# A change to a kernel

A Trainium2 kernel in raw Bass. Each change is traced through the code before it is run; then its result is given, and at the end why.

## The inputs

From the reference program:

~~~python
kernel_name = 'mk_metaformer_d1_conv_nchw128_r2_fd9990'
~~~

The reference program's inputs, by name, type and shape:

~~~text
x: float32 [16, 64, 36, 100]
L0_conv_w_d: float32 [64, 64, 1, 9]
L0_conv_w_u: float32 [64, 64, 1, 9]
L0_conv_w_r: float32 [64, 64, 9, 1]
L0_conv_w_l: float32 [64, 64, 9, 1]
L0_ffn_router_w: float32 [64, 8]
L0_ffn_router_b: float32 [8]
L0_ffn_expert_w: float32 [8, 64, 64]
L0_ffn_expert_b: float32 [8, 64]
~~~

## The kernel

This version passes the check below. Parts that the changes do not touch are left out, as marked.

~~~python
from contextlib import ExitStack
import concourse.bass as bass
from concourse import mybir
F32 = mybir.dt.float32
F32R = mybir.dt.float32r
ALU = mybir.AluOpType
ACT = mybir.ActivationFunctionType
AX = mybir.AxisListType
def metaformer_kernel(nc, x, x_col, w_d, w_u, w_r, w_l, router_w, router_b, expert_w, expert_b, out):
    HP, P, G, W, BG = out.shape
    B, C, H = G * BG, P // 2, 2 * HP
    E = expert_w.shape[0]
# ... lines 13 to 15 left out
    REG = B * W
    NV, NH = BG * WP, HP * BG
    CH = 4
    NC = REG // CH
    TN = 128
# ... lines 21 to 26 stand in the diff
        def sb(name, shape, dt=F32):
            return ctx.enter_context(nc.sbuf_tensor(name, shape, dt))
        def sem(name):
            return ctx.enter_context(nc.semaphore(name))
        act_buf = sb("act_buf", [P, HP * REG])
        rows = act_buf[:, :].rearrange("p (h g n) -> p h g n", h=H, g=G)
        cols = act_buf[:, :].rearrange("p (j g w b) -> p j g w b", j=HP, g=G, w=W)
        x_in = sb("x_in", [P, 2, CH, NC])
        COLS = 5
# ... lines 36 to 42 stand in the diff
        tok = parts[:, :].rearrange("p (s l n) -> p s l n", s=2, l=2)
        NSM = NG * E
        scratch = sb("scratch", [P, 2 * E * P + 6 * NSM])
        raw_w = scratch[:, 0:2 * nwv].rearrange("p (k s m) -> p k s m", k=2, s=SH)
        new_row = scratch[:, 0:2 * 2 * G * NV].rearrange("p (a q g n) -> p a q g n", a=2, q=2, g=G)
# ... lines 48 to 59 stand in the diff
        kbuf = sb("kbuf", [P, G, HP, BG])
        sq = sb("sq", [P, 2, NC])
        lnv = sb("lnv", [P, 2, NC])
# ... lines 63 to 69 stand in the diff
        rank_w = sb("rank_w", [P, NG, E])
# ... lines 71 to 77 stand in the diff
        CONV = [0, 1]
# ... lines 79 to 88 stand in the diff
        SEQ = 2 * TILES
        QUAD = 4
# ... lines 91 to 96 stand in the diff
        def stage(slot, p):
            return gated[stage_of(TILES * slot + p)]
# ... lines 99 to 104 stand in the diff
        SMN = 17
        GAP_STEP = 8
# ... lines 107 to 113 stand in the diff
        s_wcol = sem("s_wcol")
        s_eraw = sem("s_eraw")
        s_x = [[sem(f"s_x{slot}{g}") for g in range(G)] for slot in range(2)]
        s_id0 = sem("s_id0")
# ... lines 118 to 122 left out
        s_em = sem("s_em")
# ... lines 124 to 137 left out
        s_new = [sem(f"s_new{g}") for g in range(G)]
        s_trv = sem("s_trv")
        s_tra = sem("s_tra")
        s_k = [sem(f"s_k{g}") for g in range(G)]
# ... lines 142 to 156 stand in the diff
        s_g = sem("s_g")
        s_ga = sem("s_ga")
        s_ps = sem("s_ps")
        s_y = sem("s_y")
# ... lines 161 to 163 left out
        def halves(slot):
            return x_in[:, slot].rearrange("p (g a) n -> p g (a n)", g=G)
        @block.sync
        def _(sp):
# ... lines 168 to 175 left out
            for q in range(2):
                half = slice(q * C, (q + 1) * C)
                sp.dma_start(ew[half, 0:E * C].rearrange("p (e c) -> p e c", e=E),
                              expert_w.rearrange("e d c -> d e c")).then_inc(s_eraw, 16)
                sp.dma_start(ew[half, E * C:], router_w).then_inc(s_eraw, 16)
            sp.dma_start(eb[:, 0:E * C],
                          expert_b.rearrange("(o e) c -> o (e c)", o=1).broadcast_to([P, E * C])).then_inc(s_eraw, 16)
            sp.dma_start(eb[:, E * C:], router_b.rearrange("(o e) -> o e", o=1).broadcast_to([P, E])).then_inc(s_eraw, 16)
            with sp.Fori(1, HP // 2) as i:
# ... lines 185 to 187 left out
            def load_columns(k, slot):
                sp.dma_start(x_in[:, slot].rearrange("p c n -> p (c n)")[:, 0:COLS * REG * HP // W], x_col[k]).then_inc(s_xc[slot], 16)
# ... lines 190 to 192 left out
            with sp.Fori(1, NBLK // 2) as i:
# ... lines 194 to 197 left out
            def store(j):
                sp.wait_ge(s_o, 2 + GROUPS * (j + 1))
                for g in range(G):
                    sp.dma_start(out[j, :, g], cols[:, j, g]).then_inc(s_out, 16)
# ... lines 202 to 205 left out
        def _(pool):
            nc.gpsimd.memset(ident[:, :], 0.0).then_inc(s_id0, 1)
            pool.wait_ge(s_id0, 1)
            nc.gpsimd.affine_select(out=ident[:, :], in_=ident[:, :], compare_op=ALU.not_equal, fill=1.0,
                                    base=0, pattern=[[-1, P]], channel_multiplier=1).then_inc(s_id, 1)
            zero = eps_c[:, 2:3]
            def split_x(slot, c, n, b):
                m = n - FRONT
                src = x_in[:, slot, c]
                pool.wait_ge(s_d, n - 1)
                nc.gpsimd.tensor_tensor(x_parts[:, b, 0], src, zero.to_broadcast([P, NC]), ALU.add).then_inc(s_xp, 1)
                pool.wait_ge(s_xp, 2 * m + 1)
                nc.gpsimd.tensor_tensor(x_parts[:, b, 1], src, x_parts[:, b, 0].bitcast(F32), ALU.subtract).then_inc(s_xp, 1)
# ... lines 219 to 222 left out
            with pool.Fori(1, HP // 2) as i:
# ... lines 224 to 227 left out
            def copy_back(u, i, slot, w):
                for g in range(G):
                    pool.wait_ge(s_k[g], u + 1)
                    nc.gpsimd.tensor_tensor(cols[:, :, g, w], kbuf[:, g], x_blk[:, slot, i, g], ALU.add).then_inc(s_cb[g], 1)
# ... lines 232 to 237 left out
            with pool.Fori(1, NBLK // 2 - 1) as k:
# ... lines 239 to 242 left out
            for g in range(G):
                t = cols[:, :, g, 0]
                nc.gpsimd.tensor_tensor(t, t, x_blk[:, 1, COLS - 1, g], ALU.add).then_inc(s_cb[g], 1)
            def pair_sums(j, slot, p):
                pool.wait_ge(s_g, TILES * j + p + 1)
                if p in ACT_TILES:
# ... lines 249 to 260 stand in the diff
            nc.scalar.preload_act_table_set("natural_log_exp_and_others")
            def square(n, b):
                act.wait_ge(s_d, n + 1)
                for dst in (sq_parts[:, b, 0], sq[:, b]):
                    act.activation(dst, banks[CEN[b]][:, 0:NC], ACT.Square).then_inc(s_sqa, 1)
            def inv_std(n, b):
                act.wait_ge(s_v, n + 1)
                act.wait_ge(s_xn, n + 1)
                act.activation(lnv[:, b], banks[VAR[b]][:, 0:NC], ACT.Ln, bias=eps_c[:, 0:1]).then_inc(s_ln, 1)
                act.wait_ge(s_ln, n + 1)
                act.activation(rstd[:, b], lnv[:, b], ACT.Exp, scale=-0.5).then_inc(s_r, 1)
            def first_rows(g):
                act.wait_ge(s_row0, 2 * (g + 1))
                act.activation(carry[:, 0, g], rows[:, 0, g], ACT.Copy).then_inc(s_h[g], 1)
            act.wait_ge(s_cst, NCST)
            act.wait_ge(s_wd, 16)
            act.activation(vw[:, 0, 0], raw_w[:, 0], ACT.Copy).then_inc(s_wh, 1)
            def square_front(k):
                act.wait_ge(s_d, k + 1)
                act.activation(early[:, 0, k % 4], banks[CEN0[k % 4]][:, 0:NC], ACT.Square).then_inc(s_sq, 1)
            def inv_std_front(k):
# ... lines 282 to 284 left out
                act.activation(early[:, 1, k % 4], banks[VAR0[k % 2]][:, 0:NC], ACT.Ln, bias=eps_c[:, 0:1]).then_inc(s_ln, 1)
                act.wait_ge(s_ln, k + 1)
                act.activation(early[:, 2, k % 4], early[:, 1, k % 4], ACT.Exp, scale=-0.5).then_inc(s_r, 1)
# ... lines 288 to 297 left out
            def down_round(t, g):
                act.wait_ge(s_new[g], t)
                act.activation(carry[:, 0, g], rows[:, t, g], ACT.Copy).then_inc(s_h[g], 1)
# ... lines 301 to 310 left out
            act.activation(vw[:, 1, 0], raw_w[:, 1], ACT.Copy).then_inc(s_wh, 1)
            with act.Fori(1, (HP - 2) // 2) as i:
# ... lines 313 to 317 left out
            def round_row(t, par, q):
                for g in range(G):
                    act.wait_ge(s_new[g], t)
                    act.activation(carry[:, 0, g], new_row[:, par, q, g], ACT.Copy).then_inc(s_h[g], 1)
            def move_cross(j, par):
                for g in range(G):
                    for q in range(2):
                        dst = cols[q * C:(q + 1) * C, j, g].rearrange("p (w a) b -> p w a b", a=2)[:, :, 1 - q]
                        src = new_row[(1 - q) * C:(2 - q) * C, par, q, g].rearrange("p (w b) -> p w b", b=BG)
                        act.activation(dst, src, ACT.Copy).then_inc(s_tra, 1)
# ... lines 328 to 330 left out
            with act.Fori(0, (HP - 2) // 2) as i:
# ... lines 332 to 339 left out
            move_cross(0, 0)
            def copy_back(u, w):
                for g in range(G):
                    act.wait_ge(s_k[g], u + 1)
# ... lines 344 to 366 stand in the diff
            def gate_odd(j, slot, p):
                n = TILES * j + p
                act.wait_ge(s_sm, SMN * (j + 1))
                if later(n - stage_age(slot, p) + 1):
                    act.wait_ge(s_y, n - stage_age(slot, p) + 1)
                act.wait_ge(s_p, n + 1)
                for e in range(E):
# ... lines 374 to 418 stand in the diff
            nc.vector.memset(lnv[:, 0, 0:1], 0.0).then_inc(s_o, 2)
            nc.vector.memset(lnv[:, 0, 1:2], 0.0).then_inc(s_tra, 1)
            for g in range(G):
                nc.vector.memset(lnv[:, 1, g:g + 1], 0.0).then_inc(s_cb[g], 1)
            for q in range(2):
                for a in range(2):
                    nc.vector.memset(mean_w[q * C:(q + 1) * C, a * C:(a + 1) * C],
                                     1.0 / C if a == q else 0.0).then_inc(s_cst, 1)
            for e in range(E):
                nc.vector.memset(rank_w[:, :, e], float(E - e)).then_inc(s_cst, 1)
            nc.vector.memset(eps_c[:, 0:1], 1.0e-6).then_inc(s_cst, 1)
            nc.vector.memset(eps_c[:, 1:2], 1.0e-5).then_inc(s_cst, 1)
            nc.vector.memset(eps_c[:, 2:3], 0.0).then_inc(s_cst, 1)
            dve.wait_ge(s_id, 1)
            dve.wait_ge(s_cst, 4)
            nc.vector.tensor_tensor(center_w[:, :], ident[:, :], mean_w[:, :], ALU.subtract).then_inc(s_cst, 1)
            dve.wait_ge(s_cst, NCST)
            nc.vector.tensor_copy(mean_r[:, :], mean_w[:, :]).then_inc(s_cr, 1)
            nc.vector.tensor_copy(center_r[:, :], center_w[:, :]).then_inc(s_cr, 1)
            def low_weights(k):
                dve.wait_ge(s_wh, k + 1)
                nc.vector.tensor_tensor(vw[:, k, 1], raw_w[:, k], vw[:, k, 0].bitcast(F32), ALU.subtract).then_inc(s_wv, 1)
            def normalise_row(n, j, c, q, centred, inv):
                g, a = c // 2, c % 2
                half = slice(q * C, (q + 1) * C)
                dve.wait_ge(s_r, n + 1)
                return nc.vector.tensor_tensor(rows[a * C:(a + 1) * C, 2 * j + q, g], centred[half], inv[half], ALU.mult)
            def normalise_rows(n, b, j, c):
                for q in range(2):
                    last = normalise_row(n, j, c, q, banks[CEN[b]][:, 0:NC], rstd[:, b])
                last.then_inc(s_xn, 1)
            def normalise_front(k, q):
                return normalise_row(k, k // CH, k % CH, q, banks[CEN0[k % 4]][:, 0:NC], early[:, 2, k % 4])
            low_weights(0)
            for g in range(G):
# ... lines 454 to 456 left out
                nc.vector.tensor_tensor(carry[:, 1, g], rows[:, 0, g], carry[:, 0, g].bitcast(F32),
                                        ALU.subtract).then_inc(s_l[g], 1)
# ... lines 459 to 463 left out
            def down_step(t, g, between):
                row = rows[:, t, g]
                dve.wait_ge(s_mm[g], t)
                nc.vector.scalar_tensor_tensor(row, banks[CONV[g]][:, 0:NV], 0.0, row, ALU.max, ALU.add).then_inc(s_new[g], 1)
                between()
                dve.wait_ge(s_h[g], t + 1)
                nc.vector.tensor_tensor(carry[:, 1, g], row, carry[:, 0, g].bitcast(F32), ALU.subtract).then_inc(s_l[g], 1)
            def down_pair(i, norm=(0, 1, 2, 3), finish=(0, 1, 2, 3)):
                for m in range(CH):
                    def between():
                        if m in norm:
                            dve.wait_ge(s_sqa, 2 * (CH * i + m + 1))
                            nc.vector.tensor_tensor(sq_parts[:, m % 2, 1], sq[:, m % 2],
                                                    sq_parts[:, m % 2, 0].bitcast(F32), ALU.subtract).then_inc(s_sqb, 1)
# ... lines 478 to 482 left out
                    elif isinstance(i, int) and i == 0:
# ... lines 484 to 486 left out
            down_pair(1)
            low_weights(1)
            dve.wait_ge(s_cmean, 1)
            dve.wait_ge(s_eraw, 6 * 16)
# ... lines 491 to 509 stand in the diff
            down_pair(HP - 2, (0, 1), (0, 1, 2))
            for g in range(G):
                down_step(H - 1, g, lambda: None)
            def up_step(t, h, par, q):
                for g in range(G):
                    dve.wait_ge(s_mm[g], t)
                    nc.vector.scalar_tensor_tensor(new_row[:, par, q, g], banks[CONV[g]][:, 0:NV], 0.0, rows[:, h, g],
                                                   ALU.max, ALU.add).then_inc(s_new[g], 1)
                    dve.wait_ge(s_h[g], t + 1)
                    nc.vector.tensor_tensor(carry[:, 1, g], new_row[:, par, q, g],
                                            carry[:, 0, g].bitcast(F32), ALU.subtract).then_inc(s_l[g], 1)
            def move_same(j, par):
                for g in range(G):
                    for q in range(2):
                        half = slice(q * C, (q + 1) * C)
                        dst = cols[half, j, g].rearrange("p (w a) b -> p w a b", a=2)[:, :, q]
                        src = new_row[half, par, q, g].rearrange("p (w b) -> p w b", b=BG)
                        nc.vector.tensor_copy(dst, src).then_inc(s_trv, 1)
# ... lines 528 to 533 left out
            with dve.Fori(0, (HP - 2) // 2) as i:
# ... lines 535 to 554 left out
            for g in range(G):
                nc.vector.tensor_copy(kbuf[:, g], cols[:, :, g, 0]).then_inc(s_k[g], 1)
            def col_step(u, w):
                for g in range(G):
                    dve.wait_ge(s_hm[g], u)
                    dve.wait_ge(s_cb[g], u)
                    nc.vector.scalar_tensor_tensor(kbuf[:, g], banks[CONV[g]][:, 0:NH].rearrange("p (j b) -> p j b", j=HP), 0.0,
                                                   cols[:, :, g, w], ALU.max, ALU.add).then_inc(s_k[g], 1)
            with dve.Fori(1, W) as u:
                col_step(u, u)
            with dve.Fori(W, 2 * W - 2) as u:
                w = u * -1 + (2 * W - 2)
# ... lines 567 to 582 stand in the diff
            gap, ex, inv = (best[:, k] for k in range(3))
            work = banks[LOG][:, 0:2 * NSM].rearrange("p (k n e) -> p k n e", k=2, e=E)
            small = banks[LOG][:, 2 * NSM:2 * NSM + 3 * NG].rearrange("p (k n) -> p k n", k=3)
            m1, idx, den = (small[:, k] for k in range(3))
# ... lines 587 to 593 stand in the diff
                    lambda: v.tensor_reduce(idx, hit, AX.X, ALU.max),
                    lambda: v.tensor_tensor(first, rank_w[:, :, :], spread(idx), ALU.is_equal),
                    lambda: v.scalar_tensor_tensor(work[:, 1], first, -BIG, work[:, 0], ALU.mult, ALU.add),
                    lambda: v.tensor_reduce(gap, work[:, 1], AX.X, ALU.max),
                    lambda: v.tensor_tensor(work[:, 1], work[:, 1], spread(gap), ALU.subtract),
                    lambda: v.scalar_tensor_tensor(hit, work[:, 1], 0.0, rank_w[:, :, :], ALU.is_equal, ALU.mult),
                    lambda: v.tensor_reduce(idx, hit, AX.X, ALU.max),
                    lambda: v.tensor_tensor(work[:, 0], rank_w[:, :, :], spread(idx), ALU.is_equal),
                    lambda: v.tensor_scalar(den, ex, 1.0, None, ALU.add),
                    lambda: v.reciprocal(inv, den),
                    lambda: v.tensor_tensor(work[:, 1], work[:, 0], spread(ex), ALU.mult),
                    lambda: v.tensor_tensor(work[:, 0], work[:, 1], first, ALU.add),
                    lambda: v.tensor_tensor(gate[slot], work[:, 0], spread(inv), ALU.mult),
                ]
            def softmax(j, slot, at):
                steps = softmax_steps(j, slot)
# ... lines 610 to 616 stand in the diff
                            dve.wait_ge(s_sm, SMN * j + k)
                        steps[k]().then_inc(s_sm, 1)
            def gate_tile(j, slot, p):
                n = TILES * j + p
                if p == 0:
                    dve.wait_ge(s_sm, SMN * (j + 1))
                if later(n - stage_age(slot, p) + 1):
                    dve.wait_ge(s_y, n - stage_age(slot, p) + 1)
                dve.wait_ge(s_p, n + 1)
                qs = 1 if p in ACT_TILES else 2
                src = twin[(TILES * slot + p) % 2][:, 0:qs].rearrange("p q (e c) -> p q e c", e=E)
                scl = gate[slot][:, 2 * p:2 * p + qs].unsqueeze(3).to_broadcast([P, qs, E, C])
                dst = stage(slot, p)[:, :, 0:qs * C].rearrange("p e (q c) -> p q e c", q=qs)
                nc.vector.tensor_tensor(dst, src, scl, ALU.mult).then_inc(s_g, 1)
            def add_out(j, g):
                lo, hi = g * QUAD, min((g + 1) * QUAD, TILES)
                width, off = (QUAD * TN, 0) if hi < TILES else (TAIL, TN - TAIL)
                dst = flat(j)[:, lo * TN:lo * TN + width]
                dve.wait_ge(s_y, TILES * j + hi)
                nc.vector.tensor_tensor(dst, banks[SUM][:, off:off + width], dst, ALU.add).then_inc(s_o, 1)
            def add_behind(j, p):
                for g in range(GROUPS):
                    end = min((g + 1) * QUAD, TILES) - 1 + LAG
                    if end == p:
# ... lines 641 to 675 stand in the diff
        @block.tensor
        def _(pe):
            mm = nc.tensor.matmul
            def center(n, b):
                pe.wait_ge(s_xn, n + 1)
                pe.wait_ge(s_xp, 2 * (n - FRONT + 1))
                for l in range(2):
                    last = mm(banks[CEN[b]][:, 0:NC], center_r[:, :], x_parts[:, b, l], start=l == 0, stop=l == 1)
                last.then_inc(s_d, 1)
            def variance(n, b):
                pe.wait_ge(s_sqb, n - FRONT + 1)
                for l in range(2):
                    last = mm(banks[VAR[b]][:, 0:NC], mean_r[:, :], sq_parts[:, b, l], start=l == 0, stop=l == 1)
                last.then_inc(s_v, 1)
            def row_step(t, k, g, middle=lambda: None):
                acc = banks[CONV[g]]
                def taps(wpart, cpart, first, final):
                    for si, s in enumerate(SHIFTS):
                        lo, hi = max(0, -s) * BG, min(WP, WP - s) * BG
                        last = mm(acc[:, lo:hi], vw[:, k, wpart, si], carry[:, cpart, g, lo + s * BG:hi + s * BG],
                                  start=first and si == 0, stop=final and si == SH - 1)
                    return last
# ... lines 698 to 751 left out
            mm(banks[PREP[0]][:, 0:E * C], mean_w[:, :], ew[:, 0:E * C], start=True, stop=True)
            mm(banks[PREP[1]][:, 0:E], mean_w[:, :], ew[:, E * C:], start=True, stop=True).then_inc(s_cmean, 1)
            with pe.Fori(2, HP - 2) as i:
# ... lines 755 to 759 left out
            with pe.Fori(H, 2 * H - 2) as t:
                for g in range(G):
                    row_step(t, 1, g)
            def col_step(u, k):
                for g in range(G):
                    pe.wait_ge(s_k[g], u)
                    for si, s in enumerate(SHIFTS):
                        lo, hi = max(0, -s), min(HP, HP - s)
                        last = mm(banks[CONV[g]][:, lo * BG:hi * BG], hw[:, k, si],
                                  kbuf[:, g, lo + s:hi + s].rearrange("p j b -> p (j b)"),
                                  start=si == 0, stop=si == SH - 1)
                    last.then_inc(s_hm[g], 1)
            pe.wait_ge(s_wcol, 2 * 16)
            with pe.Fori(1, W) as u:
# ... lines 774 to 808 stand in the diff
                    if p - 2 in ACT_TILES:
                        pe.wait_ge(s_ga, act_gates(j, p - 2))
                elif later(j) and TILES + p - 2 in ACT_TILES:
                    pe.wait_ge(s_ga, act_gates(j - 1, TILES + p - 2))
                for k, (l, b) in enumerate(TERMS):
                    for q in range(2):
                        half = slice(q * C, (q + 1) * C)
                        last = mm(twin[(TILES * slot + p) % 2][:, q, 0:E * C], tok[half, slot, l, span], em[half, b],
                                  start=k == 0, stop=k == len(TERMS) - 1)
                last.then_inc(s_p, 1)
            def sum_experts(j, slot, p):
                n = TILES * j + p
                pe.wait_ge(s_ps, n + 1)
                if p % QUAD == 0:
                    pe.wait_ge(s_o, GROUPS * j + p // QUAD + 2)
                at = (p % QUAD) * TN
                for e in range(E // 2):
# ... lines 826 to 873 stand in the diff
        'L0_ffn_router_w', 'L0_ffn_router_b', 'L0_ffn_expert_w', 'L0_ffn_expert_b']
GROUPS_OF_BATCH = 2
def lay_rows(np, x):
# ... lines 877 to 879 left out
def lay_columns(np, x, cols=5):
    b, c, h, w = x.shape
    v = x[:, :, :, ::-1].reshape(GROUPS_OF_BATCH, b // GROUPS_OF_BATCH, c, h // 2, 2, w // cols, cols).transpose(5, 4, 2, 6, 0, 3, 1)
    return np.ascontiguousarray(v).reshape(w // cols, 2 * c, -1)
def lay_taps(np, w):
# ... lines 885 to 887 left out
    for k, s in enumerate(shifts):
# ... lines 889 to 898 left out
def kernel(**inputs):
# ... lines 900 to 905 left out
    for name in _INS:
# ... lines 907 to 909 left out
        elif name == 'x_col':
# ... lines 911 to 921 left out
~~~

## The check

Each version is built for the chip and then run in the instruction-level simulator with its race detector on. The run must end, and the outputs must be finite and agree with the reference within bounds. A version can fail by a data race, a semaphore race, a deadlock, NaN or inf, wrong values, a read of memory that it has not written, or a refusal by the build. The simulator fills memory that was never written with NaN and refuses most reads of bytes that still belong to an earlier tile. The race detector takes semaphore waits and drains, with what follows from them, as order. Queue order serves between TensorE's matmuls and transposes, except in the row-tile case below; on another engine it does not order a compute instruction's write after an earlier compute instruction's read, whatever the distance. It also counts as data races, when nothing orders them, two engines on one PSUM bank and 32-partition quadrant, reads included; two matmuls from different row tiles of one tiling mode into one bank and quadrant; and two Pool instructions in which different Q7 cores both read or both write the same 16 partitions, the cores being counted from each operand's start partition. A wait on an engine's compute instruction covers its earlier compute instructions. Most reads of SBUF or PSUM bytes last written under another tensor's name are refused, padding included.

## Change 1, to the kernel above

~~~diff
--- before.py
+++ after.py
@@ -21,6 +21,10 @@
     TILES = -(-REG // TN)
     TAIL = REG - (TILES - 1) * TN
     NG = TILES * 2
+    TC = 3
+    NCK = -(-TILES // TC)
+    TOKS = TILES * TN
+    CLW = P + 2 * E
     BIG = 1.0e30
     ctx = ExitStack()
     with ctx:
@@ -36,7 +40,7 @@
         NBLK = W // COLS
         x_blk = x_in[:, :, :, :].rearrange("p s c n -> p s (c n)")[:, :, 0:COLS * REG * HP // W].rearrange(
             "p s (i g j b) -> p s i g j b", i=COLS, g=G, j=HP)
-        parts = sb("parts", [P, 2 * 2 * REG], F32R)
+        parts = sb("parts", [P, 2 * 2 * TOKS], F32R)
         nwv = SH * P
         vw = parts[:, 0:4 * nwv].rearrange("p (k l s m) -> p k l s m", k=2, l=2, s=SH)
         carry = parts[:, 4 * nwv:4 * nwv + 2 * G * NV].rearrange("p (l g n) -> p l g n", l=2, g=G)
@@ -48,12 +52,16 @@
         sm = scratch[:, 2 * E * P:].rearrange("p (k n e) -> p k n e", k=6, e=E)
         logit, hit, first = (sm[:, k] for k in range(3))
         gate = [sm[:, 3], sm[:, 4]]
-        logit_row = scratch[:, 2 * E * P:2 * E * P + NSM].rearrange("p (t n) -> p t n", n=2 * E)
+        raw_logit = sm[:, 5]
+        xt = x_in[:, :, :, :].rearrange("p s c n -> p (s c n)")
+        tl = xt[:, 0:2 * TC * CLW].rearrange("p (b t n) -> p b t n", b=2, t=TC)
+        sqt = xt[:, 2 * TC * CLW:2 * TC * (CLW + P)].rearrange("p (b t n) -> p b t n", b=2, t=TC)
+        stat = sb("stat", [P, 3, 2, 2 * TC])
         late = sb("late", [P, SH * 2 * P])
         hw = late[:, 0:2 * nwv].rearrange("p (k s m) -> p k s m", k=2, s=SH)
         more = sb("more", [P, E * P])
         x_parts = sb("x_parts", [P, 2, 2, NC], F32R)
-        sq_parts = parts[:, 2 * 2 * REG - 2 * 2 * NC:].rearrange("p (b l n) -> p b l n", b=2, l=2)
+        sq_parts = parts[:, 2 * 2 * TOKS - 2 * 2 * NC:].rearrange("p (b l n) -> p b l n", b=2, l=2)
         gated = [scratch[:, 0:E * P], scratch[:, E * P:2 * E * P], late[:, 0:E * P], more[:, :]]
         gated = [g.rearrange("p (e m) -> p e m", e=E) for g in gated]
         early = act_buf[:, (HP - 8) * REG:(HP - 8) * REG + 3 * 4 * NC].rearrange("p (k b n) -> p k b n", k=3, b=4)
@@ -63,7 +71,8 @@
         rstd = sb("rstd", [P, 2, NC])
         ident = sb("ident", [P, P])
         mean_w = sb("mean_w", [P, P])
-        center_w = sb("center_w", [P, P])
+        cl_w = sb("cl_w", [P, CLW])
+        center_w = cl_w[:, 0:P]
         mean_r = sb("mean_r", [P, P], F32R)
         center_r = sb("center_r", [P, P], F32R)
         eps_c = sb("eps_c", [P, 3])
@@ -71,7 +80,6 @@
         ew = sb("ew", [P, E * C + E])
         eb = sb("eb", [P, E * C + E])
         em = sb("em", [P, 2, E * C], F32R)
-        rm = sb("rm", [P, 2, 2, E], F32R)
         best = sb("best", [P, 3, NG])
         twin = [ctx.enter_context(nc.psum_tensor(f"twin{i}", [P, 2, 512], F32)) for i in range(4)]
         banks = [twin[i // 2][:, i % 2] for i in range(8)]
@@ -79,10 +87,10 @@
         CEN, VAR = [2, 3], [4, 5]
         CEN0, VAR0 = [2, 3, 6, 7], [4, 5]
         FRONT = CH + 2
-        TLN = [4, 5]
+        CT, TB = 4, 5
         LOG, SUM = 6, 7
         PREP = [6, 7]
-        FILL_D, FILL_V = [0, 1, 2, 3], [4, 5, 7, 4]
+        FILL_CT, FILL_TB = [4, 0, 1, 2, 3], [5, 7, 5, 7, 5]
         ACT_TILES = (2, 4, 5, 6, 7, 8, 9, 10)
         TERMS = [(0, 0), (0, 1), (1, 0)]
         LAG = 2
@@ -91,6 +99,7 @@
         GROUPS = -(-TILES // QUAD)
         def act_gates(j, p):
             return len(ACT_TILES) * j + sum(a <= p for a in ACT_TILES)
+        bias_row = banks[LOG][:, 2 * NSM + 3 * NG:2 * NSM + 3 * NG + E]
         def stage_of(k):
             k = k % SEQ
             return k % 4 if k < SEQ - 6 else (k - (SEQ - 6)) % 3
@@ -99,6 +108,8 @@
         def stage_age(slot, p):
             k = TILES * slot + p
             return next(d for d in range(1, SEQ) if stage_of(k - d) == stage_of(k))
+        def tiles_of(c):
+            return range(TC * c, min(TC * (c + 1), TILES))
         def later(n):
             return not isinstance(n, int) or n > 0
         NCST = 4 + E + 3 + 1
@@ -107,7 +118,6 @@
         EX_STEP = 12
         STEP_AT = [(7, 0), (7, 1), (7, 2), (8, 0), (8, 1), (8, 2), (9, 0), (9, 1), (9, 2), (10, 0), (10, 1), (10, 2),
                    (11, 0), (11, 1), (11, 2), (12, 0), (12, 1)]
-        LOGITS_AT = (4, 5, 5, 6)
         EXP_TILE = STEP_AT[GAP_STEP - 1][0] + 1
         s_wd = sem("s_wd")
         s_wu = sem("s_wu")
@@ -142,15 +152,16 @@
         s_hm = [sem(f"s_hm{g}") for g in range(G)]
         s_xc = [sem("s_xc0"), sem("s_xc1")]
         s_cb = [sem(f"s_cb{g}") for g in range(G)]
-        s_d2 = sem("s_d2")
+        s_ct = sem("s_ct")
         s_sq2 = sem("s_sq2")
-        s_v2 = sem("s_v2")
+        s_cp = sem("s_cp")
+        s_vr = sem("s_vr")
         s_ln2 = sem("s_ln2")
         s_r2 = sem("s_r2")
         s_xn2 = sem("s_xn2")
+        s_tb = sem("s_tb")
         s_th = sem("s_th")
         s_tl = sem("s_tl")
-        s_lt = sem("s_lt")
         s_sm = sem("s_sm")
         s_ex = sem("s_ex")
         s_p = sem("s_p")
@@ -249,12 +260,32 @@
                     pool.wait_ge(s_ga, act_gates(j, p))
                 buf = stage(slot, p)
                 nc.gpsimd.tensor_tensor(buf[:, 0:4], buf[:, 0:4], buf[:, 4:8], ALU.add).then_inc(s_ps, 1)
-            def region(j, slot):
+            def scale_tokens(j, slot, c):
+                n, b, k = NCK * j + c, (slot + c) % 2, len(tiles_of(c))
+                inv = stat[:, 2, b, 0:2 * k].rearrange("p (t q) -> p t q", q=2).unsqueeze(3)
+                lg = raw_logit[:, 2 * TC * c:2 * TC * c + 2 * k].rearrange("p (t q) e -> p t q e", q=2)
+                xl = tl[:, b, 0:k, P:].rearrange("p t (q e) -> p t q e", q=2)
+                xn = tl[:, b, 0:k, 0:P].rearrange("p t (q c) -> p t q c", q=2)
+                pool.wait_ge(s_cp, n + 1)
+                pool.wait_ge(s_r2, n + 1)
+                if c == 0 and later(j):
+                    pool.wait_ge(s_sm, SMN * (j - 1) + 1)
+                nc.gpsimd.tensor_tensor(lg, xl, inv.to_broadcast([P, k, 2, E]), ALU.mult)
+                nc.gpsimd.tensor_tensor(xn, xn, inv.to_broadcast([P, k, 2, C]), ALU.mult).then_inc(s_xn2, 1)
+            def region(j, slot, now):
                 for p in range(TILES):
+                    if now is not None and 2 <= p < NCK + 2:
+                        scale_tokens(now, 1 - slot, p - 2)
                     pair_sums(j, slot, p)
-            with pool.Fori(0, HP // 2) as i:
-                region(2 * i, 0)
-                region(2 * i + 1, 1)
+            for c in range(NCK):
+                scale_tokens(0, 0, c)
+            region(0, 0, 1)
+            with pool.Fori(1, HP // 2 - 1) as i:
+                region(2 * i - 1, 1, 2 * i)
+                region(2 * i, 0, 2 * i + 1)
+            region(HP - 3, 1, HP - 2)
+            region(HP - 2, 0, HP - 1)
+            region(HP - 1, 1, None)
         @block.scalar
         def _(act):
             act.dma_start(raw_w[:, 0], w_d).then_inc(s_wd, 16)
@@ -344,23 +375,30 @@
                     act.activation(cols[:, :, g, w], kbuf[:, g], ACT.Copy).then_inc(s_cb[g], 1)
             with act.Fori(1, W - 1) as u:
                 copy_back(u, u)
-            def norm_square(j, c, bank=None):
-                act.wait_ge(s_d2, CH * j + c + 1)
-                src = banks[TLN[c % 2] if bank is None else bank]
-                act.activation(sq[:, c % 2], src[:, 0:NC], ACT.Square).then_inc(s_sq2, 1)
-            def norm_std(j, c, bank=None):
-                n = CH * j + c
-                src = banks[TLN[1 - c % 2] if bank is None else bank]
-                act.wait_ge(s_v2, n + 1)
-                act.activation(lnv[:, c % 2], src[:, 0:NC], ACT.Ln, bias=eps_c[:, 1:2]).then_inc(s_ln2, 1)
+            def copy_tokens(j, slot, c, bank=CT):
+                n, b, k = NCK * j + c, (slot + c) % 2, len(tiles_of(c))
+                src = banks[bank][:, 0:TC * CLW].rearrange("p (t n) -> p t n", t=TC)[:, 0:k]
+                act.wait_ge(s_ct, n + 1)
+                if later(n - 1):
+                    act.wait_ge(s_vr, n - 1)
+                    act.wait_ge(s_tb, n - 1)
+                act.activation(sqt[:, b, 0:k], src[:, :, 0:P], ACT.Square).then_inc(s_sq2, 1)
+                act.activation(tl[:, b, 0:k], src, ACT.Copy).then_inc(s_cp, 1)
+            def inv_std_tokens(j, slot, c):
+                n, b, k = NCK * j + c, (slot + c) % 2, len(tiles_of(c))
+                act.wait_ge(s_vr, n + 1)
+                if later(n - 1):
+                    act.wait_ge(s_xn2, n - 1)
+                act.activation(stat[:, 1, b, 0:2 * k], stat[:, 0, b, 0:2 * k], ACT.Ln, bias=eps_c[:, 1:2], scale=1.0 / C).then_inc(s_ln2, 1)
                 act.wait_ge(s_ln2, n + 1)
-                act.activation(rstd[:, c % 2], lnv[:, c % 2], ACT.Exp, scale=-0.5).then_inc(s_r2, 1)
-            def first_part(j, slot, c, bank=None):
-                xn = banks[TLN[c % 2] if bank is None else bank]
-                act.wait_ge(s_xn2, CH * j + c + 1)
+                act.activation(stat[:, 2, b, 0:2 * k], stat[:, 1, b, 0:2 * k], ACT.Exp, scale=-0.5).then_inc(s_r2, 1)
+            def first_part(j, slot, c, bank=TB):
+                n, k = NCK * j + c, len(tiles_of(c))
+                act.wait_ge(s_tb, n + 1)
                 if c == 0 and later(j - 1):
                     act.wait_ge(s_p, TILES * (j - 1))
-                act.activation(tok[:, slot, 0, c * NC:(c + 1) * NC], xn[:, 0:NC], ACT.Identity, bias=1.0).then_inc(s_th, 1)
+                act.activation(tok[:, slot, 0, TC * TN * c:TC * TN * c + TN * k], banks[bank][:, 0:TN * k],
+                               ACT.Identity, bias=1.0).then_inc(s_th, 1)
             def exponential(j):
                 act.wait_ge(s_sm, SMN * j + GAP_STEP)
                 act.activation(best[:, 1], best[:, 0], ACT.Exp).then_inc(s_ex, 1)
@@ -374,45 +412,35 @@
                     last = act.activation(stage(slot, p)[:, e, C:P], twin[(TILES * slot + p) % 2][:, 1, e * C:(e + 1) * C],
                                           ACT.Copy, scale=gate[slot][:, 2 * p + 1, e:e + 1])
                 last.then_inc(s_ga, 1)
-            def region(j, slot, now, ahead):
+            def region(j, slot, now):
                 for p in range(TILES):
-                    if now is not None and p == EXP_TILE:
-                        exponential(now)
-                    if now is not None and j is not None:
-                        if p in (0, 2, 4):
-                            first_part(now, 1 - slot, p // 2 + 1)
-                        if p in (0, 2):
-                            norm_square(now, p // 2 + 2)
-                        if p in (1, 3):
-                            norm_std(now, (p + 3) // 2)
-                    if ahead is not None:
-                        if p == 9:
-                            norm_square(ahead, 0)
-                        if p == 10:
-                            norm_std(ahead, 0)
-                        if p == 11:
-                            first_part(ahead, slot, 0)
-                            norm_square(ahead, 1)
-                        if p == 12:
-                            norm_std(ahead, 1)
-                    if j is not None and p in ACT_TILES:
+                    if now is not None:
+                        if p == EXP_TILE:
+                            exponential(now)
+                        if 2 <= p < NCK + 2:
+                            inv_std_tokens(now, 1 - slot, p - 2)
+                    if p in ACT_TILES:
                         gate_odd(j, slot, p)
-            norm_square(0, 0, FILL_D[0])
-            for c in range(CH):
-                if c < CH - 1:
-                    norm_square(0, c + 1, FILL_D[c + 1])
+                    if now is not None:
+                        if p < NCK:
+                            copy_tokens(now, 1 - slot, p)
+                        if 3 <= p < NCK + 3:
+                            first_part(now, 1 - slot, p - 3)
+            for c in range(NCK + 2):
+                if c < NCK:
+                    copy_tokens(0, 0, c, FILL_CT[c])
+                if 1 <= c <= NCK:
+                    inv_std_tokens(0, 0, c - 1)
                 if c >= 2:
-                    act.wait_ge(s_xn2, c - 1)
-                norm_std(0, c, FILL_V[c])
-                first_part(0, 0, c, FILL_D[c])
-            region(None, 1, 0, 1)
-            region(0, 0, 1, 2)
+                    first_part(0, 0, c - 2, FILL_TB[c - 2])
+            exponential(0)
+            region(0, 0, 1)
             with act.Fori(1, HP // 2 - 1) as i:
-                region(2 * i - 1, 1, 2 * i, 2 * i + 1)
-                region(2 * i, 0, 2 * i + 1, 2 * i + 2)
-            region(HP - 3, 1, HP - 2, HP - 1)
-            region(HP - 2, 0, HP - 1, None)
-            region(HP - 1, 1, None, None)
+                region(2 * i - 1, 1, 2 * i)
+                region(2 * i, 0, 2 * i + 1)
+            region(HP - 3, 1, HP - 2)
+            region(HP - 2, 0, HP - 1)
+            region(HP - 1, 1, None)
         @block.vector
         def _(dve):
             nc.vector.memset(best[:, :, :], 0.0).then_inc(s_xn, 2)
@@ -491,19 +519,16 @@
             nc.vector.tensor_tensor(ew[:, 0:E * C], ew[:, 0:E * C], banks[PREP[0]][:, 0:E * C], ALU.subtract).then_inc(s_em, 1)
             nc.vector.tensor_tensor(ew[:, E * C:], ew[:, E * C:], banks[PREP[1]][:, 0:E], ALU.subtract).then_inc(s_em, 1)
             dve.wait_ge(s_em, 2)
-            nc.vector.scalar_tensor_tensor(ew[:, :], eb[:, :], 1.0 / C, ew[:, :], ALU.mult, ALU.add).then_inc(s_em, 1)
-            dve.wait_ge(s_em, 3)
+            nc.vector.scalar_tensor_tensor(ew[:, 0:E * C], eb[:, 0:E * C], 1.0 / C, ew[:, 0:E * C], ALU.mult, ALU.add).then_inc(s_em, 1)
+            nc.vector.memset(cl_w[:, P:], 0.0).then_inc(s_em, 1)
+            dve.wait_ge(s_em, 4)
             nc.vector.tensor_copy(em[:, 0], ew[:, 0:E * C]).then_inc(s_em, 1)
-            nc.vector.memset(rm[:, :, :, :].bitcast(F32), 0.0).then_inc(s_em, 1)
-            dve.wait_ge(s_em, 5)
             for q in range(2):
                 half = slice(q * C, (q + 1) * C)
-                nc.vector.tensor_copy(rm[half, 0, q], ew[half, E * C:]).then_inc(s_em, 1)
+                nc.vector.tensor_copy(cl_w[half, P + q * E:P + (q + 1) * E], ew[half, E * C:]).then_inc(s_em, 1)
+            nc.vector.tensor_copy(bias_row, eb[:, E * C:]).then_inc(s_em, 1)
+            dve.wait_ge(s_em, 8)
             nc.vector.tensor_tensor(em[:, 1], ew[:, 0:E * C], em[:, 0].bitcast(F32), ALU.subtract).then_inc(s_em, 1)
-            dve.wait_ge(s_em, 7)
-            for q in range(2):
-                half = slice(q * C, (q + 1) * C)
-                nc.vector.tensor_tensor(rm[half, 1, q], ew[half, E * C:], rm[half, 0, q].bitcast(F32), ALU.subtract).then_inc(s_em, 1)
             with dve.Fori(1, (HP - 2) // 2) as i:
                 for u in range(2):
                     down_pair(2 * i + u)
@@ -567,16 +592,18 @@
                 col_step(u, w)
             def flat(j):
                 return cols[:, j].rearrange("p g w b -> p (g w b)")
-            def normalise(j, c, bank=None):
-                n = CH * j + c
-                xn = banks[TLN[c % 2] if bank is None else bank][:, 0:NC]
-                dve.wait_ge(s_r2, n + 1)
-                nc.vector.tensor_tensor(xn, xn, rstd[:, c % 2], ALU.mult).then_inc(s_xn2, 1)
-            def second_part(j, slot, c, bank=None):
-                xn = banks[TLN[c % 2] if bank is None else bank]
-                dve.wait_ge(s_th, CH * j + c + 1)
-                span = slice(c * NC, (c + 1) * NC)
-                nc.vector.scalar_tensor_tensor(tok[:, slot, 1, span], xn[:, 0:NC], 1.0, tok[:, slot, 0, span].bitcast(F32),
+            def square_sums(j, slot, c):
+                n, b, k = NCK * j + c, (slot + c) % 2, len(tiles_of(c))
+                dve.wait_ge(s_sq2, n + 1)
+                if later(n - 1):
+                    dve.wait_ge(s_ln2, n - 1)
+                nc.vector.tensor_reduce(stat[:, 0, b, 0:2 * k], sqt[:, b, 0:k].rearrange("p t (q c) -> p (t q) c", q=2),
+                                        AX.X, ALU.add).then_inc(s_vr, 1)
+            def second_part(j, slot, c, bank=TB):
+                n, k = NCK * j + c, len(tiles_of(c))
+                dve.wait_ge(s_th, n + 1)
+                span = slice(TC * TN * c, TC * TN * c + TN * k)
+                nc.vector.scalar_tensor_tensor(tok[:, slot, 1, span], banks[bank][:, 0:TN * k], 1.0, tok[:, slot, 0, span].bitcast(F32),
                                                ALU.add, ALU.subtract).then_inc(s_tl, 1)
             def spread(v):
                 return v.unsqueeze(2).to_broadcast([P, NG, E])
@@ -587,7 +614,7 @@
             def softmax_steps(j, slot):
                 v = nc.vector
                 return [
-                    lambda: v.tensor_reduce(logit_row, banks[LOG][:, 0:2 * NSM].rearrange("p (t l n) -> p t n l", l=2, n=2 * E), AX.X, ALU.add),
+                    lambda: v.tensor_tensor(logit, raw_logit, bias_row.unsqueeze(1).to_broadcast([P, NG, E]), ALU.add),
                     lambda: v.tensor_reduce(m1, logit, AX.X, ALU.max),
                     lambda: v.tensor_tensor(work[:, 0], logit, spread(m1), ALU.subtract),
                     lambda: v.scalar_tensor_tensor(hit, work[:, 0], 0.0, rank_w[:, :, :], ALU.is_equal, ALU.mult),
@@ -610,7 +637,7 @@
                 for k in range(SMN):
                     if STEP_AT[k] == at:
                         if k == 0:
-                            dve.wait_ge(s_lt, j + 1)
+                            dve.wait_ge(s_xn2, NCK * (j + 1))
                         elif k == EX_STEP:
                             dve.wait_ge(s_ex, j + 1)
                         if k > 0:
@@ -641,35 +668,35 @@
                         add_out(j, g)
                     elif end == TILES + p and later(j):
                         add_out(j - 1, g)
-            def region(j, slot, now, ahead):
+            def region(j, slot, now):
                 for p in range(TILES):
-                    if now is not None and j is not None and p in (0, 2, 4):
-                        normalise(now, p // 2 + 1)
-                    if ahead is not None and p == 11:
-                        normalise(ahead, 0)
                     for part in range(3):
-                        if j is not None:
-                            if part == 2:
-                                add_behind(j, p)
-                            elif part == 0:
-                                gate_tile(j, slot, p)
+                        if part == 0:
+                            gate_tile(j, slot, p)
+                            if now is not None:
+                                if 1 <= p < NCK + 1:
+                                    square_sums(now, 1 - slot, p - 1)
+                                if 4 <= p < NCK + 4:
+                                    second_part(now, 1 - slot, p - 4)
+                        if part == 2:
+                            add_behind(j, p)
                         if now is not None:
                             softmax(now, 1 - slot, (p, part))
-                    if now is not None and j is not None and p in (0, 2, 4):
-                        second_part(now, 1 - slot, p // 2 + 1)
-                    if ahead is not None and p == 11:
-                        second_part(ahead, slot, 0)
-            for c in range(CH):
-                normalise(0, c, FILL_D[c])
-                second_part(0, 0, c, FILL_D[c])
-            region(None, 1, 0, 1)
-            region(0, 0, 1, 2)
+            for c in range(NCK + 2):
+                if c < NCK:
+                    square_sums(0, 0, c)
+                if c >= 2:
+                    second_part(0, 0, c - 2, FILL_TB[c - 2])
+            for p in range(TILES):
+                for part in range(3):
+                    softmax(0, 0, (p, part))
+            region(0, 0, 1)
             with dve.Fori(1, HP // 2 - 1) as i:
-                region(2 * i - 1, 1, 2 * i, 2 * i + 1)
-                region(2 * i, 0, 2 * i + 1, 2 * i + 2)
-            region(HP - 3, 1, HP - 2, HP - 1)
-            region(HP - 2, 0, HP - 1, None)
-            region(HP - 1, 1, None, None)
+                region(2 * i - 1, 1, 2 * i)
+                region(2 * i, 0, 2 * i + 1)
+            region(HP - 3, 1, HP - 2)
+            region(HP - 2, 0, HP - 1)
+            region(HP - 1, 1, None)
             for g in range(GROUPS):
                 if min((g + 1) * QUAD, TILES) - 1 + LAG >= TILES:
                     add_out(HP - 1, g)
@@ -774,35 +801,34 @@
                 col_step(u, 0)
             with pe.Fori(W, 2 * W - 2) as u:
                 col_step(u, 1)
-            def center_tokens(j, c, bank=None):
-                n = CH * j + c
-                if bank is None:
-                    pe.wait_ge(s_ln2, n)
-                dst = banks[TLN[c % 2] if bank is None else bank]
-                mm(dst[:, 0:NC], center_w[:, :], cols[:, j].rearrange("p g w b -> p (g w b)")[:, c * NC:(c + 1) * NC],
-                   start=True, stop=True).then_inc(s_d2, 1)
-            def variance_tokens(j, c, bank=None):
-                n = CH * j + c
-                pe.wait_ge(s_sq2, n + 1)
-                if bank is None:
-                    pe.wait_ge(s_tl, n)
-                dst = banks[TLN[1 - c % 2] if bank is None else bank]
-                mm(dst[:, 0:NC], mean_w[:, :], sq[:, c % 2], start=True, stop=True).then_inc(s_v2, 1)
             def tile_lo(p):
                 return min(p * TN, REG - TN)
-            def logits(j, slot, c):
-                pe.wait_ge(s_tl, CH * j + c + 1)
-                if c == 0 and later(j):
-                    pe.wait_ge(s_sm, SMN * j)
-                for p in range(TILES):
-                    if c * NC < tile_lo(p) + TN <= (c + 1) * NC:
-                        for l in range(2):
-                            last = mm(banks[LOG][:, 4 * E * p:4 * E * (p + 1)], tok[:, slot, l, tile_lo(p):tile_lo(p) + TN],
-                                      rm[:, :, :, :].rearrange("p l q e -> p (l q e)"), start=l == 0, stop=l == 1)
-                if c == CH - 1:
-                    last.then_inc(s_lt, 1)
+            def tokens(j, slot, c, bank=CT):
+                n = NCK * j + c
+                if later(n):
+                    if bank == CT:
+                        pe.wait_ge(s_cp, n)
+                flat = cols[:, j].rearrange("p g w b -> p (g w b)")
+                for i, p in enumerate(tiles_of(c)):
+                    last = mm(banks[bank][:, CLW * i:CLW * (i + 1)], flat[:, tile_lo(p):tile_lo(p) + TN], cl_w[:, :],
+                              start=True, stop=True)
+                last.then_inc(s_ct, 1)
+            def channels(j, slot, c, bank=TB):
+                n, b = NCK * j + c, (slot + c) % 2
+                pe.wait_ge(s_xn2, n + 1)
+                if bank == TB:
+                    if later(n):
+                        pe.wait_ge(s_tl, n)
+                elif c >= 2:
+                    pe.wait_ge(s_tl, n - 1)
+                for i, p in enumerate(tiles_of(c)):
+                    last = mm(banks[bank][:, TN * i:TN * (i + 1)], tl[:, b, i, 0:P], ident[:, :],
+                              start=True, stop=True, is_transpose=True)
+                last.then_inc(s_tb, 1)
             def experts(j, slot, p):
-                n, span = TILES * j + p, slice(tile_lo(p), tile_lo(p) + TN)
+                n, span = TILES * j + p, slice(TN * p, TN * (p + 1))
+                if p % TC == 0:
+                    pe.wait_ge(s_tl, NCK * j + p // TC + 1)
                 if later(n - 1):
                     pe.wait_ge(s_g, n - 1)
                 if p >= 2:
@@ -826,48 +852,32 @@
                     last = mm(banks[SUM][:, at:at + TN], stage(slot, p)[:, e], ident[:, :],
                               start=e == 0, stop=e == E // 2 - 1, is_transpose=True)
                 last.then_inc(s_y, 1)
-            def region(j, slot, now, ahead):
+            def region(j, slot, now):
                 for p in range(TILES):
-                    if j is not None:
-                        experts(j, slot, p)
+                    experts(j, slot, p)
                     if now is not None:
-                        if j is not None and p in (1, 3):
-                            variance_tokens(now, (p + 3) // 2)
-                        if j is not None and p in (0, 2):
-                            center_tokens(now, p // 2 + 2)
-                        for c in range(CH):
-                            if p == LOGITS_AT[c]:
-                                logits(now, 1 - slot, c)
-                    if ahead is not None:
-                        if p == 9:
-                            center_tokens(ahead, 0)
-                        if p in (10, 12):
-                            variance_tokens(ahead, p // 2 - 5)
-                        if p == 11:
-                            center_tokens(ahead, 1)
-                    if j is not None:
-                        if p >= LAG:
-                            sum_experts(j, slot, p - LAG)
-                        elif later(j):
-                            sum_experts(j - 1, 1 - slot, TILES + p - LAG)
-            pe.wait_ge(s_em, 10)
+                        if p < NCK:
+                            tokens(now, 1 - slot, p)
+                        if 3 <= p < NCK + 3:
+                            channels(now, 1 - slot, p - 3)
+                    if p >= LAG:
+                        sum_experts(j, slot, p - LAG)
+                    elif later(j):
+                        sum_experts(j - 1, 1 - slot, TILES + p - LAG)
+            pe.wait_ge(s_em, 9)
             for g in range(G):
                 pe.wait_ge(s_cb[g], 2 * W - 1)
-            center_tokens(0, 0, FILL_D[0])
-            for c in range(CH):
-                if c < CH - 1:
-                    center_tokens(0, c + 1, FILL_D[c + 1])
-                if c == CH - 1:
-                    pe.wait_ge(s_ln2, 1)
-                variance_tokens(0, c, FILL_V[c])
-            region(None, 1, 0, 1)
-            region(0, 0, 1, 2)
-            with pe.Fori(1, HP // 2 - 1) as i:
-                region(2 * i - 1, 1, 2 * i, 2 * i + 1)
-                region(2 * i, 0, 2 * i + 1, 2 * i + 2)
-            region(HP - 3, 1, HP - 2, HP - 1)
-            region(HP - 2, 0, HP - 1, None)
-            region(HP - 1, 1, None, None)
+            for c in range(NCK):
+                tokens(0, 0, c, FILL_CT[c])
+            for c in range(NCK):
+                channels(0, 0, c, FILL_TB[c])
+            region(0, 0, 1)
+            for i in range(1, HP // 2 - 1):
+                region(2 * i - 1, 1, 2 * i)
+                region(2 * i, 0, 2 * i + 1)
+            region(HP - 3, 1, HP - 2)
+            region(HP - 2, 0, HP - 1)
+            region(HP - 1, 1, None)
             for p in range(TILES - LAG, TILES):
                 sum_experts(HP - 1, 1, p)
 _INS = ['x', 'x_col', 'L0_conv_w_d', 'L0_conv_w_u', 'L0_conv_w_r', 'L0_conv_w_l',
~~~

### Trace

1. The hunks in order.
 - Constants: TC=3, NCK, TOKS, CLW=P+2E. `parts` is widened.
 - `raw_logit` is sm[:,5]; `tl` and `sqt` are views of `x_in`; `stat` is a new tensor.
 - `sq_parts` moves. `cl_w` replaces `center_w`. `rm` is removed.
 - Banks: CT=4, TB=5, plus fill lists. `bias_row` sits in bank 6. `tiles_of` is added and LOGITS_AT removed.
 - Semaphores s_ct, s_cp, s_vr, s_tb are added; s_d2, s_v2, s_lt are removed.
 - Pool: `scale_tokens` and a new region.
 - Activation: `copy_tokens`, `inv_std_tokens`, `first_part`, region, fill.
 - Vector: the s_em chain, `square_sums`, `second_part`, softmax step 0, region.
 - TensorE: `tokens`, `channels`, `experts` span and wait, region, fill, and a Python loop in place of Fori.

2. Sizes. Pool adds buf[:, 0:4] to buf[:, 4:8], so E=8; P=128 and C=64 follow from the input shapes. STEP_AT runs to tile 12 and the fill lists have five entries, which fits TILES=13 and NCK=5, the last chunk holding one tile. CLW=144, so 3*144=432 columns fit a bank. NSM=208, so `bias_row` is columns 494 to 502 of bank 6, inside 512. `tl` and `sqt` take 6*272=1632 words of `x_in`, and 2*REG is at least 3072. SBUF growth is about 1.1 KB; the full total cannot be formed because dimension lines are left out.

3. Are the weights complete before TensorE starts? s_em: two subtractions give 2, the STT 3, the memset 4, the em copy 5, two cl_w copies 7, bias_row 8, em[:,1] 9. `pe.wait_ge(s_em, 9)` matches. The zeroed part of cl_w is overwritten only after `dve.wait_ge(s_em, 4)`. The router weights are centred, so multiplying raw tokens by them gives centred logits, and the bias is added in softmax step 0. That step has one PSUM input, which is legal on Vector. The algebra holds.

4. Does anybody still read `x_in` when `copy_tokens` writes it? The Activation write follows s_ct, whose TensorE producer follows `pe.wait_ge(s_cb[g], 2 * W - 1)`. Pool's last x_blk reads increment s_cb. That orders it. The tensor name is unchanged.

5. Buffer parity: b=(slot+c)%2, and n=5j+c with slot=j%2 has the same parity, so b alternates with n. Before reusing `tl`/`sqt`, copy n waits `s_vr >= n-1` and `s_tb >= n-1`, which cover the reduction and transposes of chunk n-2. channels(n-2) waited for s_xn2, which also covers the Pool logit product issued before it. `stat` rows are guarded by s_ln2 >= n-1 (row 0) and s_xn2 >= n-1 (rows 1 and 2). No race shows here.

6. Fill, run by hand. TensorE issues tokens 0..4 into banks 4,0,1,2,3 with no s_cp wait, since only c=0 has bank==CT and n=0 there. It then issues channels 0..4.
 - Activation c=0: copy 0. c=1: copy 1, inv_std 0. c=2: copy 2 needs s_tb >= 1. channels 0 needs s_xn2 >= 1; Pool needs s_cp >= 1 and s_r2 >= 1, both already issued.
 - c=4: copy 4 needs s_tb >= 3. channels 2 needs s_xn2 >= 3 and s_tl >= 2, and first_part 1 was issued at c=3.
 - c=6: first_part 4 needs s_tb=5. channels 4 needs s_tl >= 4, met by second_part 3 in Vector's c=5.
 The fill ends with s_ct=5, s_cp=5, s_tb=5, s_xn2=5, s_tl=5.

7. Are banks 0 to 3 and 7 free afterwards? channels 4 waited s_xn2 >= 5, and Pool before it waited s_cp >= 5, so Activation's reads of banks 0-3 precede experts(0). For bank 7, sum_experts waits s_ps, which follows s_g from a Vector instruction issued after second_part 3. This is ordered.

8. exponential(0) waits s_sm >= 8. Vector reaches step 8 after s_xn2 >= 5, and its step 12 waits s_ex >= 1. No cycle here.

9. Region(0, 0, 1), so now=1 and n=5+c. The TensorE order per p is experts(p), `tokens(now, 1 - slot, p)` for p<5, then `channels(now, 1 - slot, p - 3)` for 3<=p<8.
 - p=0: tokens n=5 waits s_cp >= 5, met. Activation copy n=5 needs s_ct 6, s_vr >= 4, s_tb >= 4, all met. s_cp=6.
 - p=1: tokens n=6 waits s_cp >= 6. Copy n=6 needs s_tb >= 5, met. s_cp=7.
 - p=2: tokens n=7 waits s_cp >= 7, met. Activation at p=2 runs inv_std n=5, gate_odd(2), then copy n=7. That copy needs `act.wait_ge(s_tb, n - 1)`, i.e. s_tb >= 6. The count is 5.

10. Who raises s_tb to 6? The printed incrementer is `last.then_inc(s_tb, 1)` in channels, and the next one is channels(1, c=0), n=5, at TensorE p=3. In front of it in that iteration stands tokens n=8, which executes `pe.wait_ge(s_cp, n)`, s_cp >= 8. The count reaches 8 only when copy n=7 completes, and copy n=7 waits for s_tb >= 6. So TensorE waits for Activation's copy 7, which waits for the channels 5 queued behind TensorE's wait.

11. Can anything break the ring? The bank argument defaults to CT in the region, so the s_cp wait is active. The credit memsets printed on Vector raise s_o, s_tra, s_cb and s_xn, not s_tb or s_cp. The fill avoided the ring by using five separate CT banks. TensorE's queue lets only weight loads pass matmuls; matmuls stay in program order, and a sequencer wait blocks what follows. The ring holds on every schedule.

12. Remaining places. Raw logits for now=1 wait s_sm >= 1, which is met. The twelve other tiles' expert spans agree with the padded tok layout, and the last tile uses tile_lo=REG-128 with TAIL handled in add_out. The unrolled TensorE loop gives the same iterations as the Fori of the other engines.

13. Weighing: the data orders and the arithmetic close, and the fill completes. In the first steady region the wait s_cp >= 8 on TensorE and s_tb >= 6 on Activation hold each other, with channels n=5 behind the first. It is certain and no earlier fault was found. The forecast is a deadlock.

Verdict before the run: it deadlocks (chance of passing: 3 in 100).

### Result

The version deadlocked.

~~~text
DeadlockException: Deadlock detected!
simulate(): machine quiescent with 22 timeline(s) still parked — deadlock:
  Core 0: ACT waits for PE, PE waits for ACT.
  The program has branches, so an instruction said to be still to come may never run.
  Core 0: ACT is stuck at I-1647 (Activation, kernel.py:385): s_tb (Sem151) is 5 and must be >= 6. PE I-4891 (Matmult, kernel.py:825) would add 1, but comes 6 instructions after I-4884, where PE is stuck; 84 more instructions would add to it.
  Core 0: PE is stuck at I-4884 (Matmult, kernel.py:813): s_cp (Sem146) is 7 and must be >= 8. A
~~~

## Trying a fix

Step 10 holds: Activation's `s_tb` 5 of 6 is copy n=7; TensorE's `s_cp` 7 of 8 is tokens n=8, with channels n=5 queued behind. The credit from chunk c-2 must precede work on chunk c. `first_part` behind `copy_tokens` and `second_part` behind `square_sums` close the next rings through `s_tl`.

~~~diff
--- before.py
+++ after.py
@@ -423,8 +423,8 @@
                         gate_odd(j, slot, p)
                     if now is not None:
+                        if 3 <= p < NCK + 3:
+                            first_part(now, 1 - slot, p - 3)
                         if p < NCK:
                             copy_tokens(now, 1 - slot, p)
-                        if 3 <= p < NCK + 3:
-                            first_part(now, 1 - slot, p - 3)
             for c in range(NCK + 2):
                 if c < NCK:
@@ -675,8 +675,8 @@
                             gate_tile(j, slot, p)
                             if now is not None:
+                                if 4 <= p < NCK + 4:
+                                    second_part(now, 1 - slot, p - 4)
                                 if 1 <= p < NCK + 1:
                                     square_sums(now, 1 - slot, p - 1)
-                                if 4 <= p < NCK + 4:
-                                    second_part(now, 1 - slot, p - 4)
                         if part == 2:
                             add_behind(j, p)
@@ -857,8 +857,8 @@
                     experts(j, slot, p)
                     if now is not None:
+                        if 3 <= p < NCK + 3:
+                            channels(now, 1 - slot, p - 3)
                         if p < NCK:
                             tokens(now, 1 - slot, p)
-                        if 3 <= p < NCK + 3:
-                            channels(now, 1 - slot, p - 3)
                     if p >= LAG:
                         sum_experts(j, slot, p - LAG)
~~~

At p=3 channels n=5 needs only `s_xn2` 6 and `s_tl` 5, then releases copy n=7. At p=4 channels n=6 gets `s_tl` 6 from `second_part` before `square_sums` n=8 waits for copy n=8; n=7 channels releases copy n=9 the same way. No wait, count or buffer changes, and each moved call carries its own waits, so the data orders stand. The remaining risk is a fault behind the deadlock: a race in a later region, a left-out line, or the numerical bounds. Chance of passing: 80 in 100.

The patched version passed the check.

The run confirms that the three swaps together end the deadlock and bare no second fault; it tested no swap alone, and the patched version was not run on a chip. The patch cures the ring and keeps two buffers. It gives up tokens running ahead: from chunk 3 they queue behind the `s_xn2` and `s_tl` waits of `channels`. "The credit from chunk c-2 must precede work on chunk c" holds for `copy_tokens`; on TensorE `channels` c-3 precedes `tokens` c.

## Why change 1 failed

On an in-order queue, a wait that blocks must be fed by work that does not stand behind it. The rule comes from the code's own waits and from TensorE's program order. In the region, with `tl` two buffers deep and the tokens in the one bank CT, copy n needs the transposes of n-2, and the tokens of n+1 need copy n, so those transposes have to be issued before those tokens.

Before the change each blocking wait was fed from earlier in the queues: `center_tokens` n waits for `s_ln2` n, which follows `variance_tokens` n-1, issued at an earlier p of the same region, in the region before or in the fill.

A chip would hang too: the code's own waits are unsatisfiable, which the Trainium skill's page "Debugging Trainium Hangs" lists among the usual causes.

The trace in hindsight. The forecast was right, and by the real cause. Steps 9 to 11 decided it, and they hold: they reached the message's values, with channels n=5 queued behind the tokens of chunk 8. In step 2 TILES=13 and E=8 are inferred from printed uses. The result settles that the fill completes: s_tb stood at 5, and s_cp stood at 7, which Activation reaches only in the region behind its fill. The trace stopped at the first ring and did not follow `s_tl` at p=3 and p=4, where the order of `first_part` and `second_part` mattered next. The patched version keeps the new s_em chain, logits and fill order, so the steps that closed those agree with its pass.

To carry over. When a producer stage and the stage that frees its buffer are moved to different loop offsets on one in-order queue, count how many chunks are in flight between them and compare that with the buffer depth in the steady region, not only in the fill. Then check the order of the two stages inside one loop step, on each engine of the chain.
